# A change to a kernel

A Trainium2 kernel in raw Bass. Each change is traced through the code before it is run; then its result is given, and at the end why.

## The inputs

The reference program's inputs, by name, type and shape:

~~~text
L0_attn_x: float32 [4, 1024, 128]
L0_attn_w_q: float32 [128, 1024]
L0_attn_w_k: float32 [128, 1024]
L0_attn_w_v: float32 [128, 1024]
L0_attn_w_proj: float32 [1024, 128]
L0_attn_b_proj: float32 [128]
L0_attn_ln_gamma: float32 [128]
L0_attn_ln_beta: float32 [128]
L0_ffn_gate_w: float32 [32, 128]
L0_ffn_gate_bias: float32 [32]
L0_ffn_w_gate: float32 [32, 64, 128]
L0_ffn_w_up: float32 [32, 64, 128]
L0_ffn_w_down: float32 [32, 128, 64]
L0_ffn_sh_gate: float32 [128, 128]
L0_ffn_sh_up: float32 [128, 128]
L0_ffn_sh_down: float32 [128, 128]
L1_attn_W_qkv: float32 [128, 384]
L1_attn_b_qkv: float32 [384]
L1_attn_W_out: float32 [128, 128]
L1_attn_b_out: float32 [128]
L1_ffn_Wg: float32 [128, 8]
L1_ffn_bg: float32 [8]
L1_ffn_W1: float32 [8, 128, 512]
L1_ffn_b1: float32 [8, 512]
L1_ffn_W2: float32 [8, 512, 128]
L1_ffn_b2: float32 [8, 128]
L1_ffn_gamma: float32 [128]
L1_ffn_beta: float32 [128]
L2_attn_A_real: float32 [128]
L2_attn_A_imag: float32 [128]
L2_attn_B_real: float32 [128]
L2_attn_B_imag: float32 [128]
L2_attn_C_real: float32 [128]
L2_attn_C_imag: float32 [128]
L2_attn_D: float32 [128]
L2_ffn_w_router: float32 [128, 8]
L2_ffn_b_router: float32 [8]
L2_ffn_w1: float32 [8, 128, 512]
L2_ffn_b1: float32 [8, 512]
L2_ffn_w2: float32 [8, 512, 128]
L2_ffn_b2: float32 [8, 128]
L3_attn_Wq: float32 [128, 256]
L3_attn_bq: float32 [256]
L3_attn_Wk: float32 [128, 256]
L3_attn_bk: float32 [256]
L3_attn_Wv: float32 [128, 256]
L3_attn_bv: float32 [256]
L3_attn_Wg: float32 [128, 256]
L3_attn_bg: float32 [256]
L3_attn_Wo: float32 [256, 128]
L3_attn_bo: float32 [128]
L3_ffn_index_b: int32 [256]
L3_ffn_index_t: int32 [256]
L3_ffn_sw1: float32 [64, 128]
L3_ffn_sb1: float32 [64]
L3_ffn_sw2: float32 [64, 128]
L3_ffn_sb2: float32 [64]
L3_ffn_sw3: float32 [128, 64]
L3_ffn_sb3: float32 [128]
L3_ffn_s_ln_g: float32 [64]
L3_ffn_s_ln_b: float32 [64]
L3_ffn_sg_w: float32 [1, 128]
L3_ffn_sg_b: float32 [1]
L3_ffn_eg_w: float32 [8, 128]
L3_ffn_eg_b: float32 [8]
L3_ffn_exp_bias: float32 [8]
L3_ffn_ew1: float32 [8, 64, 128]
L3_ffn_eb1: float32 [8, 64]
L3_ffn_ew2: float32 [8, 64, 128]
L3_ffn_eb2: float32 [8, 64]
L3_ffn_ew3: float32 [8, 128, 64]
L3_ffn_eb3: float32 [8, 128]
L3_ffn_sel_ln_g: float32 [64]
L3_ffn_sel_ln_b: float32 [64]
~~~

## The kernel

This version passes the check below. Parts that the changes do not touch are left out, as marked.

~~~python
import concourse.bass as bass
from concourse import mybir
from contextlib import ExitStack
F32 = mybir.dt.float32
F16 = mybir.dt.float16
BF16 = mybir.dt.bfloat16
I32 = mybir.dt.int32
U32 = mybir.dt.uint32
ALU = mybir.AluOpType
ACT = mybir.ActivationFunctionType
AX = mybir.AxisListType
P = 128
D = 128
BATCH, SEQ = 4, 1024
TOK = BATCH * SEQ
NT = TOK // P
CH = 512
NCH = TOK // CH
TPC = CH // P
DMA = 16
# ... lines 21 to 30 left out
    def sb(self, name, shape, dt=F32):
        return self.stack.enter_context(self.nc.sbuf_tensor(f"{self.name}_{name}", shape, dt))
    def ps(self, name, shape, dt=F32):
        return self.stack.enter_context(self.nc.psum_tensor(f"{self.name}_{name}", shape, dt))
    def sem(self, name):
        self.sems.append(self.nc.alloc_semaphore(f"{self.name}_{name}"))
        return self.sems[-1]
# ... lines 38 to 41 left out
        self.eng, self.sem, self.n = eng, sem, 0
# ... lines 43 to 50 left out
def make_identity(nc, ident):
    with Stage(nc, "ident") as st:
        cleared, made = st.sem("cleared"), st.sem("made")
# ... lines 54 to 61 left out
def layernorm_stage(nc, ident, x_d, x, xn, xnT):
    NG = 4
    GT = NT // NG
    with Stage(nc, "norm0") as st:
# ... lines 66 to 68 left out
        loaded = [st.sem(f"loaded{g}") for g in range(NG)]
# ... lines 70 to 77 left out
        def _(dve):
            link = Chain(dve, dve_step)
            for g in range(NG):
                c = slice(g * GT, (g + 1) * GT)
                dve.wait_ge(loaded[g], DMA)
                tiles = range(g * GT, (g + 1) * GT)
# ... lines 84 to 116 left out
def wide_attention_stage(nc, ident, xnT, w_q, w_k, w_v, o_d, scale_d, w_d):
# ... lines 118 to 122 left out
    KT = SEQ // P
    QT = qchunk // P
    UPC = QT * heads
    NC = SEQ // qchunk
    U = UPC * NC
    NI = BATCH * groups
    NPROB = 4
# ... lines 130 to 134 left out
    PARTS = ((0, 0), (0, 1), (1, 0))
# ... lines 136 to 139 left out
    with Stage(nc, "attn0") as st:
# ... lines 141 to 146 left out
        prob = st.sb("prob", [P, NPROB, SEQ])
        p_hi, p_lo = (st.sb(n, [P, 2, heads, KT, qchunk], F16) for n in ("p_hi", "p_lo"))
        nmax, sums = st.sb("nmax", [P, 2, U]), st.sb("sums", [P, 2, U])
# ... lines 150 to 155 left out
        score = st.ps("score", [P, 2, SEQ])
        turn = [st.ps(f"turn{n}", [P, KH, P]) for n in range(2)]
        acc = st.ps("acc", [P, CH])
# ... lines 159 to 179 left out
        def _(sp):
            def load_in(i, slot, split_w):
                b, g = i // groups % BATCH, i % groups
                for part in range(2):
                    sp.dma_start(xb[part][:, slot, :], x_all[part][:, bass.ds(b * SEQ, SEQ)]).then_inc(in_loaded[slot], DMA)
                    sp.dma_start(w[part][:, slot, :, :], split_w[part][:, :, bass.ds(g * P, P)]).then_inc(in_loaded[slot], DMA)
            def stack_k(i, slot):
                sp.wait_ge(lo_ready, 4 * i + 2)
                for h in range(heads):
                    for dst, src in zip(k, (hi, lo)):
                        for r in range(2):
                            sp.dma_start(dst[r * HD:(r + 1) * HD, slot, h, :], src[h * HD:(h + 1) * HD, 1, :]).then_inc(stacked[slot], DMA)
            def stack_q(i, slot):
                sp.wait_ge(lo_ready, 4 * i + 4)
                for h in range(heads):
                    for r, src in enumerate((hi, lo)):
                        sp.dma_start(q[r * HD:(r + 1) * HD, slot, h, :], src[h * HD:(h + 1) * HD, 0, :]).then_inc(stacked[slot], DMA)
            def store(i, c):
                s = c % 2
                sp.wait_ge(normed, NC * i + c + 1)
                b, g = i // groups, i % groups
                sp.dma_start(o_d[bass.ds(g, 1), :, bass.ds(b * SEQ + c * qchunk, qchunk)].rearrange("a r t -> (a r) t"), out[:, s, :]
                             ).then_inc(out_stored[s], DMA)
# ... lines 203 to 211 left out
            def body(i, slot, first, final):
# ... lines 213 to 215 left out
                if not final:
                    sp.wait_ge(made, 6 * (i + 1))
                    load_in(i + 2, slot, w_d)
                    if not first:
                        sp.wait_ge(scored, U * i)
# ... lines 221 to 226 left out
            for which, src in enumerate((w_q, w_k, w_v)):
                sp.dma_start(w_in[:, which, :], src).then_inc(w_loaded, DMA)
# ... lines 229 to 231 left out
            for part in range(2):
                sp.dma_start(w_d[part], w_all[part]).then_inc(w_stored, DMA)
# ... lines 234 to 243 left out
            for s in range(2):
                sp.wait_ge(out_stored[s], DMA * NC * NI // 2)
            sp.wait_ge(in_loaded[0], DMA * INS * (NI // 2 + 1))
        @block.tensor
        def _(pe):
            def scores(i, slot, u, first):
                if u == 0:
                    pe.wait_ge(stacked[slot], (i // 2 + 1) * STACKS * DMA)
                if not (first and u < 2):
                    pe.wait_ge(exped, U * i + u - 1)
                c, r = divmod(u, UPC)
                t, h = divmod(r, heads)
                qt = c * QT + t
                for half in range(SEQ // CH):
                    for n in range(NK):
                        last = nc.tensor.matmul(score[:, u % 2, half * CH:(half + 1) * CH],
                                                q[:, slot, h, qt * P:(qt + 1) * P],
                                                k[n][:, slot, h, half * CH:(half + 1) * CH], start=(n == 0), stop=(n == NK - 1))
                last.then_inc(scored, 1)
            def turn_unit(n, u, any_before):
                pe.wait_ge(exped, n + 1)
# ... lines 265 to 287 left out
            def weigh(g, slot, c, tiles, any_before):
                if tiles[0] == 0:
                    pe.wait_ge(split_lo, 2 * UPC * (g + 1))
                    if any_before:
                        pe.wait_ge(normed, g)
                for t in tiles:
                    for n, (vs, ps) in enumerate(((v_hi, p_hi), (v_hi, p_lo), (v_lo, p_hi))):
                        for h in range(heads):
                            last = nc.tensor.matmul(acc[h * HD:(h + 1) * HD, :], vs[:, slot, t, h * HD:(h + 1) * HD],
                                                    ps[:, c % 2, h, t, :], start=(t == 0 and n == 0), stop=(t == KT - 1 and n == 2))
                if tiles[-1] == KT - 1:
                    last.then_inc(weighed, 1)
# ... lines 300 to 345 left out
        def _(act):
            def split(g, c, n, u, any_used):
                t, h = divmod(u % UPC, heads)
                for half in range(2):
                    act.wait_ge(turned, 2 * n + half + 1)
                    if any_used and half == 0:
                        act.wait_ge(weighed, g - 1)
                    nc.scalar.activation(p_hi[:, c % 2, h, half * KH:(half + 1) * KH, t * P:(t + 1) * P], turn[half][:], ACT.Copy,
                                         scale=PROB_SCALE).then_inc(split_hi, 1)
            def body(i, slot, first, final):
                for u in range(U):
                    act.wait_ge(maxed, U * i + u + 1)
                    if not (first and u < NPROB):
                        act.wait_ge(turned, 2 * (U * i + u - NPROB + 1))
                    nc.scalar.activation(prob[:, u % NPROB, :], score[:, u % 2, :], ACT.Exp,
                                         bias=nmax[:, slot, u:u + 1], accum_out=sums[:, slot, u:u + 1]).then_inc(exped, 1)
# ... lines 362 to 366 left out
            def take(i, slot, what, half, any_before):
                n = list(PIECES.values()).index((what, half))
                act.wait_ge(made, 6 * i + n + 1)
                if what == "v":
                    if any_before and half == 0:
                        act.wait_ge(weighed, NC * (i - 1))
# ... lines 373 to 379 left out
            for n, (src, parts, scale) in enumerate(inputs()):
                if n == 1:
                    act.wait_ge(w_loaded, 3 * DMA)
                nc.scalar.activation(parts[0], src, ACT.Copy, scale=scale).then_inc(all_hi, 1)
# ... lines 384 to 388 left out
        def _(dve):
# ... lines 390 to 396 left out
            def maximum(i, slot, u):
                dve.wait_ge(scored, U * i + u + 1)
                nc.vector.tensor_reduce(nmax[:, slot, u:u + 1], score[:, u % 2, :], AX.X, ALU.max, negate=True).then_inc(maxed, 1)
            def invert(g, slot, c):
                dve.wait_ge(exped, UPC * (g + 1))
# ... lines 402 to 407 left out
            def normalise(i, c, any_before):
                g, s = NC * i + c, c % 2
                nth = NC // 2 * i + c // 2
                dve.wait_ge(weighed, g + 1)
# ... lines 412 to 416 left out
            def take_low(i, slot, what, half):
                n = list(PIECES.values()).index((what, half))
                if what == "v":
                    own = (slice(None), slot, slice(half * TPC, (half + 1) * TPC), slice(None))
                    dve.wait_ge(v_hi_ready, 2 * i + half + 1)
                    nc.vector.scalar_tensor_tensor(out=v_lo[own], in0=small[:].rearrange("p (t e) -> p t e", t=TPC), scalar=SCALE[what],
# ... lines 423 to 427 left out
                own = (slice(None), WHICH[what], slice(half * CH, (half + 1) * CH))
                nc.vector.scalar_tensor_tensor(out=lo[own], in0=small[:], scalar=SCALE[what], in1=hi[own],
                                               op0=ALU.mult, op1=ALU.subtract).then_inc(lo_ready, 1)
            def body(i, slot, first, final):
                if first:
                    maximum(i, slot, 0)
                for u in range(U):
                    if u + 1 < U:
                        maximum(i, slot, u + 1)
                    elif not final:
                        maximum(i + 1, 1 - slot, 0)
                    c, r = divmod(u, UPC)
# ... lines 440 to 443 left out
                    if not (first and u == 0):
                        last_c = (u - 1) // UPC
                        split(NC * i + last_c, last_c % NC, U * i + u - 1, (u - 1) % U, not (first and last_c < 2))
# ... lines 447 to 450 left out
            for n, (src, parts, scale) in enumerate(inputs()):
                dve.wait_ge(all_hi, n + 1)
                nc.vector.scalar_tensor_tensor(out=parts[1], in0=src, scalar=scale, in1=parts[0], op0=ALU.mult, op1=ALU.subtract
                                               ).then_inc(all_lo, 1)
            for what, half in PIECES.values():
                take_low(0, 0, what, half)
            iterations(dve, body)
            invert(G - 1, 1, NC - 1)
            normalise(NI - 1, NC - 2, True)
            split(G - 1, NC - 1, U * NI - 1, U - 1, True)
            inv_copy(G - 1, NC - 1)
            normalise(NI - 1, NC - 1, True)
# ... lines 463 to 509 stand in the diff
                body(2 * j + 1, 1, False, False)
                body(2 * j + 2, 0, False, False)
# ... lines 512 to 542 stand in the diff
                        sp.dma_start(dst.rearrange("(g h r) t -> h g r t", h=HG, r=R)[
                                         h, bass.ds(g, 1), :, bass.ds(b * SEQ + half * CH, CH)].rearrange("a r t -> (a r) t"),
                                     out[h * COL + n * R:h * COL + (n + 1) * R, half, :]).then_inc(stored, DMA)
# ... lines 546 to 700 stand in the diff
def output_projection(nc, name, o_d, sums_d, scale, w, bias, residual, s, beside=None):
    KH = o_d.shape[0] // P
    with Stage(nc, name) as st:
        o = st.sb("o", [P, 2, KH, CH])
        wt = st.sb("wt", [P, KH, D])
        bias_b = st.sb("bias_b", [P, D])
        sums = st.sb("sums", [P, 2, KH, CH]) if sums_d is not None else None
        y = st.sb("y", [P, 2, TPC, D]) if residual else None
        acc = st.ps("acc", [P, 2, TPC, D])
# ... lines 710 to 725 left out
        def _(sp):
            if job:
                job.load(sp)
            sp.dma_start(wt[:], w.rearrange("(k p) d -> p k d", p=P)).then_inc(consts, DMA)
            sp.dma_start(bias_b[:], broadcast_rows(bias)).then_inc(consts, DMA)
            def load(i, slot, first):
                if not first:
                    sp.wait_ge(projected, i - 1)
                sp.dma_start(o[:, slot, :, :], o_d.rearrange("(k p) t -> p k t", p=P)[:, :, bass.ds(i * CH, CH)]
                             ).then_inc(o_loaded[slot], DMA)
                if sums_d is not None:
                    sp.dma_start(sums[:, slot, :, :], sums_d.rearrange("(k p) t -> p k t", p=P)[:, :, bass.ds(i * CH, CH)]
                                 ).then_inc(o_loaded[slot], DMA)
            iterations(sp, load)
# ... lines 740 to 780 left out
def combine_stage(nc, name, ident, x, s, s_norm, f_d, f_turned, f_norm, x_out, xn_d, xnT, weight_d=None, place_d=None):
    NG = 4
    GT = NT // NG
    wide = [P, GT, D]
    with Stage(nc, name) as st:
# ... lines 786 to 790 left out
        if picks:
# ... lines 792 to 794 left out
            gathered = [st.sem(f"gathered{g}") for g in range(NG)]
# ... lines 796 to 802 left out
        loaded = [st.sem(f"loaded{g}") for g in range(NG)]
        var_ready, std_ready, f_ready, gated, xn_ready, x_ready = (
            st.sem(n) for n in ("var_ready", "std_ready", "f_ready", "gated", "xn_ready", "x_ready"))
        turned, evacuated, stored = (st.sem(n) for n in ("turned", "evacuated", "stored"))
# ... lines 807 to 820 left out
        def _(sp):
# ... lines 822 to 829 left out
            for g in range(NG):
                if not picks and not f_turned:
                    sp.dma_start(f[:, grp(g), :], rows(f_d)[:, grp(g), :]).then_inc(loaded[g], DMA)
            for g in range(NG):
                if last_stage:
                    sp.wait_ge(x_ready, g + 1)
                    sp.dma_start(rows(x_out)[:, grp(g), :], x[:, grp(g), :]).then_inc(stored, DMA)
                elif xn_d is not None:
                    sp.wait_ge(xn_ready, g + 1)
                    sp.dma_start(rows(xn_d)[:, grp(g), :], s[:, grp(g), :]).then_inc(stored, DMA)
            if last_stage or xn_d is not None:
                sp.wait_ge(stored, DMA * NG)
        @block.vector
        def _(dve):
            link = Chain(dve, dve_step)
            roots = [0]
            def normalise(out, src, norm, eps):
# ... lines 847 to 852 left out
                nc.vector.tensor_scalar(var[:].unsqueeze(2), moments[:, :, 1:2], eps, None, ALU.add).then_inc(var_ready, 1)
# ... lines 854 to 866 left out
            def ahead(g):
                if not picks and not f_turned:
                    dve.wait_ge(loaded[g], DMA)
                if s_norm:
                    link(normalise(s[:, grp(g), :], s[:, grp(g), :], s_norm, s_norm[2]))
                if f_turned:
                    dve.wait_ge(f_tp, g + 1)
                    src = ftp[:]
                else:
                    src = f[:, grp(g), :]
# ... lines 877 to 887 left out
                if f_norm:
                    normalise(f[:, grp(g), :], src, f_norm, f_norm[2]).then_inc(f_ready, 1)
                elif f_turned:
                    nc.vector.tensor_copy(f[:, grp(g), :], src).then_inc(f_ready, 1)
# ... lines 892 to 926 left out
        def _(act):
# ... lines 928 to 932 left out
            def ahead(g):
# ... lines 934 to 938 left out
                else:
                    act.wait_ge(loaded[g], DMA)
# ... lines 941 to 952 left out
def grouped_routing_stage(nc, ident, xnT, w, bias, cT_d):
    E = 32
    PARTS = 3
    with Stage(nc, "route0") as st:
        wr, wT = st.sb("wr", [E, D]), st.sb("wT", [P, E])
        bias_b = st.sb("bias_b", [P, E])
        score, pick, tmp = (st.sb(n, [P, NT, E]) for n in ("score", "pick", "tmp"))
        comb = st.sb("comb", [P, NT, E])
        rest = st.sb("rest", [P, NT, E])
        parts = st.sb("parts", [P, NT, PARTS, E], BF16)
# ... lines 963 to 965 left out
        pair, pair2 = st.sb("pair", [P, NT, 8, 8]), st.sb("pair2", [P, NT, 8, 8])
        before = st.sb("before", [P, 8, 8])
# ... lines 968 to 973 left out
        consts, made, stored = (st.sem(n) for n in ("consts", "made", "stored"))
# ... lines 975 to 1071 left out
def gated_experts_stage(nc, ident, xnT, cT_d, weights, fT):
# ... lines 1073 to 1077 left out
    PARTS = ((0, 0), (0, 1), (1, 0))
    NX = 4
    with Stage(nc, "experts0") as st:
# ... lines 1081 to 1092 left out
        acc = st.ps("acc", [P, CH])
# ... lines 1094 to 1256 left out
class ExpertWeights:
    LOADS = 3
# ... lines 1259 to 1261 left out
        sb = lambda n, width: ctx.enter_context(nc.sbuf_tensor(f"{name}_{n}", [P, width], F32))
        self.w1, self.b1, self.w2 = (sb(n, E * F) for n in ("w1", "b1", "w2"))
    def load(self, sp, loaded):
        w1_d, b1_d, w2_d, _ = self.weights_d
        sp.dma_start(self.w1[:].rearrange("d (e f) -> d e f", e=w1_d.shape[0]), w1_d.rearrange("e d f -> d e f")).then_inc(loaded, DMA)
        sp.dma_start(self.b1[:], broadcast_rows(b1_d.rearrange("e f -> (e f)"))).then_inc(loaded, DMA)
        sp.dma_start(self.w2[:].rearrange("p (k d) -> p k d", d=D), w2_d.rearrange("e (k p) d -> p (e k) d", p=P)).then_inc(loaded, DMA)
class RowScatter:
# ... lines 1270 to 1273 left out
        self.loaded, self.sent, self.weights_in = st.sem("send_loaded"), st.sem("sent"), st.sem("weights_in")
    def load(self, sp):
        sp.dma_start(self.send[:], self.send_d[:]).then_inc(self.loaded, DMA)
        if self.held is None:
            sp.dma_start(self.rows[:], rows(self.xn_d)).then_inc(self.loaded, DMA)
        self.weights.load(sp, self.weights_in)
# ... lines 1280 to 1288 left out
class RowGather:
# ... lines 1290 to 1292 left out
        self.loaded, self.got = st.sem("place_loaded"), st.sem("got")
    def load(self, sp):
        sp.dma_start(self.place[:], self.place_d[:]).then_inc(self.loaded, DMA)
# ... lines 1296 to 1303 left out
def dispatch_stage(nc, name, kind, xnT, w, bias, blocks, xs_d, send_d, place_d, weight_d, expert_d):
# ... lines 1305 to 1310 left out
    with Stage(nc, name) as st:
# ... lines 1312 to 1314 left out
        score, shifted, mask, hot, weight, keep, rank, place, place2 = (
            st.sb(n, full) for n in ("score", "shifted", "mask", "hot", "weight", "keep", "rank", "place", "place2"))
        pair, pair2 = st.sb("pair", [P, NT, E, E]), st.sb("pair2", [P, NT, E, E])
        before = st.sb("before", [P, E, E])
# ... lines 1319 to 1323 left out
        slot, kept, send = (st.sb(n, [P, 2, NT]) for n in ("slot", "kept", "send"))
        wsel = st.sb("wsel", [P, 2, NT])
        send_i, slot_i = st.sb("send_i", [P, 2, NT], I32), st.sb("slot_i", [P, 2, NT], I32)
        first_i, first = st.sb("first_i", [P, blocks], I32), st.sb("first", [P, blocks])
# ... lines 1328 to 1333 left out
        (consts, made, zero_made, zeroed, logits, shifted_ready, exped, dve_step, mask_ready, counted, maps_ready, stored) = (st.sem(n) for n in names)
# ... lines 1335 to 1359 left out
        def _(pe):
            mm = nc.tensor.matmul
# ... lines 1362 to 1461 left out
def sorted_experts_stage(nc, name, ident, blocks, xs_d, expert_d, weights, y_d):
# ... lines 1463 to 1465 left out
    UNROLL = 4
    NL = blocks // UNROLL
    assert blocks % UNROLL == 0 and NL >= 3
    with Stage(nc, name) as st:
# ... lines 1470 to 1482 left out
        stored, loaded = st.sem("stored"), [st.sem(f"loaded{u}") for u in range(UNROLL)]
# ... lines 1484 to 1512 left out
        def _(pe):
            mm = nc.tensor.matmul
# ... lines 1515 to 1603 left out
def project_l1(nc, xnT, w_qkv, b_qkv, q_d, k_d, v_d):
    HEADS, HD, GROUP = 16, 8, 4
    with Stage(nc, "proj1") as st:
        w, b_col, bv_b = st.sb("w", [P, 3 * D]), st.sb("b_col", [P, 2]), st.sb("bv_b", [P, D])
        full, rest = st.sb("full", [P, 2, CH]), st.sb("rest", [P, 2, CH])
        part = [st.sb(f"part{n}", [P, 2, TOK], BF16) for n in range(3)]
        v = st.sb("v", [P, NT, D])
        ps = st.ps("ps", [P, 4, CH])
        consts, made, full_ready, step, parts_ready, v_ready, stored = (
# ... lines 1613 to 1794 left out
def linear_attention_stage(nc, ident, xnT, Wq, bq, Wk, bk, Wv, bv, Wg, bg, Wo, bo, s):
# ... lines 1796 to 1800 left out
    with Stage(nc, "linattn") as st:
# ... lines 1802 to 1810 left out
        sc, prob, probT = (st.sb(n, [P, BATCH, P]) for n in ("sc", "prob", "probT"))
        nmax, total = st.sb("nmax", [P, BATCH]), st.sb("total", [P, BATCH])
# ... lines 1813 to 1836 left out
        def _(sp):
            def load(n, slot):
                sp.dma_start(xc[:, slot, :, :], xnT.rearrange("d (b t) -> d b t", b=BATCH)[:, :, bass.ds(n % NCHUNK * P, P)]
                             ).then_inc(x_loaded[slot], DMA)
# ... lines 1841 to 1862 left out
        def _(pe):
            mm = nc.tensor.matmul
# ... lines 1865 to 1964 left out
        def _(dve):
# ... lines 1966 to 1976 left out
            def body(n, slot, first, final):
                link = Chain(dve, step)
                STEPS = 4
# ... lines 1980 to 2018 left out
def shared_ffn_stage(nc, ident, xnT, sw1, sb1, sw2, sb2, sw3, sb3, ln_g, ln_b, f_d):
    H = 64
    wide = [P, TPC, H]
    with Stage(nc, "shared") as st:
# ... lines 2023 to 2040 left out
        x_loaded, stored = [st.sem(f"x_loaded{s}") for s in range(2)], st.sem("stored")
# ... lines 2042 to 2073 left out
        def _(pe):
            mm = nc.tensor.matmul
# ... lines 2076 to 2103 left out
        def _(act):
# ... lines 2105 to 2110 left out
            def copy_out(i, slot):
                act.wait_ge(out_ready, i + 1)
                nc.scalar.activation(y[:, bass.ds(i * TPC, TPC), :], out[:, slot, :, :], ACT.Copy).then_inc(out_copied, 1)
# ... lines 2114 to 2126 left out
        def _(dve):
            V = nc.vector
            dve.wait_ge(consts, NCONST * DMA)
            def body(i, slot, first, final):
                STEPS = 9
# ... lines 2132 to 2148 left out
                V.tensor_tensor(zs, zs, beta[:].unsqueeze(1).to_broadcast(wide), ALU.add).then_inc(z_ready, 1)
            iterations(dve, body)
def routed_ffn_stage(nc, ident, xn_d, f_d, index_b, index_t, sg_w, sg_b, eg_w, eg_b, exp_bias, ew1, eb1, ew2, eb2, ew3, eb3,
                     ln_g, ln_b):
    M = index_b.shape[0] // P
# ... lines 2154 to 2156 left out
    with Stage(nc, "routed") as st:
        ib, it = st.sb("ib", [P, M], I32), st.sb("it", [P, M], I32)
        fb, ft, neg = (st.sb(n, [P, M]) for n in ("fb", "ft", "neg"))
        row = st.sb("row", [P, M], I32)
# ... lines 2161 to 2168 left out
        before = st.sb("before", [P, E, E])
# ... lines 2170 to 2172 left out
        pair, pair2 = st.sb("pair", [P, M, E, E]), st.sb("pair2", [P, M, E, E])
# ... lines 2174 to 2179 left out
        score = st.ps("score", [P, M, E + 1])
# ... lines 2181 to 2184 left out
        (consts, made, idx_loaded, row_ready, gathered, turned, copied, scored, sig_done, step, two_ready, two_done, projected,
         silu_done, var_ready, std_ready, z_ready, out_ready, old_loaded, new_ready, stored) = (st.sem(n) for n in names)
# ... lines 2187 to 2191 left out
        def _(sp):
            for m in range(M):
                for dst, src in ((ib, index_b), (it, index_t)):
                    sp.dma_start(dst[:, m:m + 1], column(src[m * P:(m + 1) * P])).then_inc(idx_loaded, DMA)
            for dst, src in ((raw[:, 0, :, :], ew1.rearrange("(k e) h d -> (e h) k d", e=2)),
# ... lines 2197 to 2202 left out
                sp.dma_start(dst, src).then_inc(consts, DMA)
        @block.gpsimd
        def _(pool):
# ... lines 2206 to 2216 left out
            for m in range(M):
                pool.indirect_dma_start(out=f_d[:, :], out_offset=at(m), in_=new[:, m, :], in_offset=None).then_inc(stored, DMA)
            pool.wait_ge(stored, DMA * M)
        @block.tensor
        def _(pe):
            mm = nc.tensor.matmul
# ... lines 2223 to 2242 left out
            last.then_inc(scored, 1)
# ... lines 2244 to 2264 left out
        def _(act):
# ... lines 2266 to 2271 left out
            act.wait_ge(scored, 1)
            nc.scalar.activation(sc[:], score[:], ACT.Sigmoid).then_inc(sig_done, 1)
# ... lines 2274 to 2276 left out
            nc.scalar.activation(two[:], two[:], ACT.Exp).then_inc(two_done, 1)
# ... lines 2278 to 2284 left out
        def _(dve):
# ... lines 2286 to 2294 left out
            V.tensor_copy(row[:], fb[:]).then_inc(row_ready, 1)
# ... lines 2296 to 2314 left out
            V.tensor_tensor(two[:], two[:], over(red[:].unsqueeze(2), [P, M, 2]), ALU.subtract).then_inc(two_ready, 1)
# ... lines 2316 to 2341 left out
def recurrent_block_kernel(nc, a, out):
    def scratch(name, shape, dt=F32):
        return nc.dram_tensor(name, shape, dt).ap()
    def inputs(prefix, names):
        return [a[prefix + n] for n in names.split()]
    xn = scratch("xn", [TOK, D])
    f = scratch("f", [TOK, D])
    cT = scratch("cT", [96, TOK], BF16)
    BLOCKS = 2 * TOK // P + 8
    sorted_x, sorted_y = scratch("sorted_x", [BLOCKS * P, D]), scratch("sorted_y", [BLOCKS * P, D])
    send, place = scratch("send", [P, 2, NT], I32), scratch("place", [P, 2, NT], I32)
    pick_weight, owner = scratch("pick_weight", [P, 2, NT]), scratch("owner", [1, BLOCKS], I32)
    with ExitStack() as ctx:
        ident = ctx.enter_context(nc.sbuf_tensor("identity", [P, P], F32))
# ... lines 2356 to 2365 left out
        o0 = scratch("o0", [8, P, TOK])
        wide_attention_stage(nc, ident, xnT, *inputs("L0_attn_", "w_q w_k w_v"), o0, scratch("inv0", [2, 8, P]),
                             scratch("w0", [2, P, 3, SEQ], F16))
        output_projection(nc, "out0", o0.rearrange("g r t -> (g r) t"), None, None, a["L0_attn_w_proj"], a["L0_attn_b_proj"], True, s)
        grouped_routing_stage(nc, ident, xnT, a["L0_ffn_gate_w"], a["L0_ffn_gate_bias"], cT)
        with ExitStack() as held:
            fT = held.enter_context(nc.sbuf_tensor("fT", [P, TOK], F32))
            gated_experts_stage(nc, ident, xnT, cT, inputs("L0_ffn_", "w_gate w_up w_down sh_gate sh_up sh_down"), fT)
            combine_stage(nc, "mix0", ident, x, s, (a["L0_attn_ln_gamma"], a["L0_attn_ln_beta"], 1e-6), fT, True, None, None, None, xnT)
        q1, k1 = scratch("q1", [3, P, TOK], BF16), scratch("k1", [3, P, TOK], BF16)
        v1, o1, sums1 = scratch("v1", [4, TOK, 32]), scratch("o1", [P, TOK]), scratch("sums1", [P, TOK])
        dispatch(1, "top2", BLOCKS, "Wg bg")
# ... lines 2378 to 2384 stand in the diff
            picked = [held.enter_context(nc.sbuf_tensor(f"picked{j}", [P, NT, D], F32)) for j in range(2)]
            output_projection(nc, "out1", o1, sums1, D ** -0.5, a["L1_attn_W_out"], a["L1_attn_b_out"], False, s,
                              lambda st: RowGather(st, sorted_y, place, picked))
            combine_stage(nc, "mix1", ident, x, s, None, picked, False, (a["L1_ffn_gamma"], a["L1_ffn_beta"], 1e-5), None, xn, xnT,
                          pick_weight)
        ROOM = 5 * TOK // 4 // P
        dispatch(2, "capacity", ROOM, "w_router b_router")
        with ExitStack() as held:
            weights = ExpertWeights(held, nc, "experts2", inputs("L2_ffn_", "w1 b1 w2 b2"))
            ssm_stage(nc, ident, xnT, *inputs("L2_attn_", "A_real A_imag B_real B_imag C_real C_imag D"), s,
# ... lines 2395 to 2402 left out
def kernel(**inputs):
# ... lines 2404 to 2409 left out
    for name, value in inputs.items():
# ... lines 2411 to 2413 left out
    out = nc.dram_tensor("out", (BATCH, SEQ, D), F32, kind="ExternalOutput").ap()
    recurrent_block_kernel(nc, args, out)
    return _run(nc, [arrays], core_ids=[0]).results[0]["out"]
~~~

## The check

Each version is built for the chip and then run in the instruction-level simulator with its race detector on. The run must end, and the outputs must be finite and agree with the reference within bounds. A version can fail by a data race, a semaphore race, a deadlock, NaN or inf, wrong values, a read of memory that it has not written, or a refusal by the build. The simulator fills memory that was never written with NaN and refuses most reads of bytes that still belong to an earlier tile. The race detector takes semaphore waits and drains, with what follows from them, as order. Queue order serves between TensorE's matmuls and transposes, except in the row-tile case below; on another engine it does not order a compute instruction's write after an earlier compute instruction's read, whatever the distance. It also counts as data races, when nothing orders them, two engines on one PSUM bank and 32-partition quadrant, reads included; two matmuls from different row tiles of one tiling mode into one bank and quadrant; and two Pool instructions in which different Q7 cores both read or both write the same 16 partitions, the cores being counted from each operand's start partition. A wait on an engine's compute instruction covers its earlier compute instructions. Most reads of SBUF or PSUM bytes last written under another tensor's name are refused, padding included.

## Change 1, to the kernel above

~~~diff
--- before.py
+++ after.py
@@ -463,47 +463,48 @@
 def narrow_attention_stage(nc, ident, q_d, k_d, v_d, o_d, l_d, max_d, beside):
     HEADS, R = 16, 8
     HG = 4
+    PAIR = 2
+    NP = HG // PAIR
     COL = P // HG
     NG = HEADS // HG
     Q_PARTS, K_PARTS = (0, 0, 1, 1, 0, 2), (0, 1, 0, 1, 2, 0)
     STACK = len(Q_PARTS) * R
-    SHIFT = 64
+    ROWS = P // PAIR
     NI = BATCH * NG
-    QT, KT = SEQ // P, SEQ // P
+    KT = SEQ // P
     NQ = SEQ // CH
-    PAIRS = NQ * KT
-    U = 2 * PAIRS
-    ITEMS = HG * QT * 2
-    NPROB = 8
-    NPEEK = 3
-    AHEAD = 6
-    PER_PAIR = ITEMS // PAIRS
-    assert U % NPROB == 0 and NI % 2 == 0
+    STEPS = NQ * KT
+    U = STEPS * NP
+    TILES = U * PAIR
+    NPROB = 4 * HG
+    RING = 3
+    NPEEK = 2
+    LEAD = 10
+    HALF_ITEMS = U // NQ
+    BLK = 32
+    assert NI % 2 == 0 and NP == 2 and NQ == 2 and TILES % NPROB == 0 and HG * TPC <= BLK
     with Stage(nc, "attn1") as st:
-        qm, km = st.sb("qm", [P, 2, HG, SEQ], BF16), st.sb("km", [P, 2, HG, SEQ], BF16)
-        qe, ke = st.sb("qe", [P, 2, HG, SEQ], BF16), st.sb("ke", [P, 2, HG, SEQ], BF16)
+        qe, ke = st.sb("qe", [P, 2, NP, SEQ], BF16), st.sb("ke", [P, 2, NP, SEQ], BF16)
         v = st.sb("v", [P, 2, KT, HG, COL])
-        prob = st.sb("prob", [P, NPROB, 2, CH])
-        half_max = st.sb("half_max", [P, ITEMS // 2, 2])
-        nmax = st.sb("nmax", [P, ITEMS // 2])
-        nmaxT = st.sb("nmaxT", [ITEMS // 2, P], BF16)
+        prob = st.sb("prob", [P, NPROB, CH])
+        half_max = st.sb("half_max", [P, 2, HG, KT])
+        nmax, nmaxT = st.sb("nmax", [P, NQ, BLK], BF16), st.sb("nmaxT", [P, NQ, BLK], BF16)
         out = st.sb("out", [P, NQ, CH])
         job = beside(st)
-        peek = st.ps("peek", [P, NPEEK, CH])
-        score = st.ps("score", [P, 2, 2, CH])
+        peek = st.ps("peek", [P, NPEEK, PAIR, CH])
+        score = st.ps("score", [P, RING, CH])
         acc = st.ps("acc", [P, CH])
-        loaded_m, loaded_e, shift_in = ([st.sem(f"{n}{s}") for s in range(2)] for n in ("loaded_m", "loaded_e", "shift_in"))
-        shift_out, stored = st.sem("shift_out"), st.sem("stored")
-        first_zeroed, ke_zeroed, row_set = (st.sem(n) for n in ("first_zeroed", "ke_zeroed", "row_set"))
-        zeroed, peeked, maxed, merged, scored, exped, weighed, read_out, max_ready = (
-            st.sem(n) for n in ("zeroed", "peeked", "maxed", "merged", "scored", "exped", "weighed", "read_out", "max_ready"))
+        loaded, v_loaded, shift_in = ([st.sem(f"{n}{s}") for s in range(2)] for n in ("loaded", "v_loaded", "shift_in"))
+        shift_out, stored, cleared = st.sem("shift_out"), st.sem("stored"), st.sem("cleared")
+        peeked, maxed, merged, max_ready, scored, exped, weighed, read_out = (
+            st.sem(n) for n in ("peeked", "maxed", "merged", "max_ready", "scored", "exped", "weighed", "read_out"))
         block = st.block()
-        LOADS_M, LOADS_E = 2 * len(Q_PARTS), 2 * len(Q_PARTS) + HG
+        LOADS = 2 * len(Q_PARTS) * PAIR
+        SHIFTS = PAIR
         STORES = 2 * HG
-        MSTEPS = ITEMS + 1
-        def peek_items(i, u):
-            first = (u + AHEAD) % U // 2 * PER_PAIR
-            return i + (1 if u < U - AHEAD else 2), range(first, first + 1) if u % 2 == 0 else range(first + 1, first + PER_PAIR)
+        BLOCKS = P // BLK
+        def item_beside(i, slot, k):
+            return (i + 1, 1 - slot, k - LEAD) if k >= LEAD else (i, slot, k - LEAD + U)
         def iterations(eng, body):
             body(0, 0, True, False)
             with eng.Fori(0, (NI - 2) // 2) as j:
@@ -512,31 +513,33 @@
             body(NI - 1, 1, False, True)
         @block.sync
         def _(sp):
-            def load_stack(dst, src, order, i, slot, sem):
-                b, g = i // NG % BATCH, i % NG
-                for blk, part in enumerate(order):
-                    sp.dma_start(dst[blk * R:(blk + 1) * R, slot, :, :],
-                                 src[part][bass.ds(g * HG * R, HG * R), bass.ds(b * SEQ, SEQ)].rearrange("(h r) t -> r h t", r=R)
-                                 ).then_inc(sem, DMA)
-            def load_m(i, slot):
-                load_stack(qm, q_d, Q_PARTS, i, slot, loaded_m[slot])
-                load_stack(km, k_d, K_PARTS, i, slot, loaded_m[slot])
-            def load_e(i, slot):
+            def load(i, slot):
                 b, g = i // NG, i % NG
-                load_stack(qe, q_d, Q_PARTS, i, slot, loaded_e[slot])
-                load_stack(ke, k_d, K_PARTS, i, slot, loaded_e[slot])
+                for dst, src, order in ((qe, q_d, Q_PARTS), (ke, k_d, K_PARTS)):
+                    for blk, part in enumerate(order):
+                        parts = src[part][bass.ds(g * HG * R, HG * R), bass.ds(b * SEQ, SEQ)].rearrange("(m n r) t -> n r m t", n=PAIR, r=R)
+                        for n in range(PAIR):
+                            sp.dma_start(dst[n * ROWS + blk * R:n * ROWS + (blk + 1) * R, slot, :, :], parts[n]).then_inc(loaded[slot], DMA)
+            def load_v(i, slot):
+                b, g = i // NG, i % NG
                 for h in range(HG):
                     sp.dma_start(v[:, slot, :, h, 0:R],
                                  v_d[bass.ds(g, 1), bass.ds(b * SEQ, SEQ), h * R:(h + 1) * R].rearrange("a (t p) e -> p (a t) e", p=P)
-                                 ).then_inc(loaded_e[slot], DMA)
-            def shift(i, slot):
-                sp.wait_ge(max_ready, i + 1)
-                sp.dma_start(max_d[slot], nmaxT[:]).then_inc(shift_out, DMA)
-                sp.wait_ge(shift_out, DMA * (i + 1))
-                sp.dma_start(qe[SHIFT:SHIFT + 1, slot, :, :],
-                             max_d[slot].rearrange("(a h t) p -> a h (t p)", a=1, h=HG)).then_inc(shift_in[slot], DMA)
-            def store(i, half):
+                                 ).then_inc(v_loaded[slot], DMA)
+            def shift(i, slot, c):
+                sp.wait_ge(max_ready, NQ * i + c + 1)
+                for j in range(BLOCKS):
+                    sp.dma_start(max_d[slot, c].rearrange("a (j q) -> a j q", j=BLOCKS)[:, j, :],
+                                 nmaxT[j * BLK:j * BLK + HG * TPC, c, :]).then_inc(shift_out, DMA)
+                sp.wait_ge(shift_out, DMA * BLOCKS * (NQ * i + c + 1))
+                for n in range(PAIR):
+                    row = n * ROWS + STACK
+                    sp.dma_start(qe[row:row + 1, slot, :, c * CH:(c + 1) * CH],
+                                 max_d[slot, c].rearrange("(a m n t) q -> n a m (t q)", a=1, m=NP, n=PAIR)[n]).then_inc(shift_in[slot], DMA)
+            def store(i, half, any_before):
                 b, g = i // NG, i % NG
+                if any_before:
+                    sp.wait_ge(stored, DMA * STORES * (NQ * i + half))
                 sp.wait_ge(read_out, NQ * i + half + 1)
                 for n, dst in enumerate((o_d, l_d)):
                     for h in range(HG):
@@ -546,155 +549,139 @@
             def body(i, slot, first, final):
                 if not final:
                     if not first:
-                        sp.wait_ge(weighed, PAIRS * i)
-                    load_e(i + 1, 1 - slot)
-                    sp.wait_ge(peeked, MSTEPS * (i + 1))
-                    load_m(i + 2, slot)
+                        sp.wait_ge(scored, U * i)
+                    load(i + 1, 1 - slot)
+                    if not first:
+                        sp.wait_ge(weighed, STEPS * i)
+                    load_v(i + 1, 1 - slot)
                 if not first:
-                    store(i - 1, 1)
-                store(i, 0)
+                    store(i - 1, 1, True)
+                shift(i, slot, 1)
+                store(i, 0, not first)
                 if not final:
-                    shift(i + 1, 1 - slot)
-            sp.wait_ge(first_zeroed, 2)
-            load_m(0, 0)
-            sp.wait_ge(zeroed, 4)
-            sp.wait_ge(ke_zeroed, 1)
-            load_e(0, 0)
-            load_m(1, 1)
+                    shift(i + 1, 1 - slot, 0)
+            sp.wait_ge(cleared, 5)
+            load(0, 0)
+            load_v(0, 0)
             job.load(sp)
-            shift(0, 0)
+            shift(0, 0, 0)
             iterations(sp, body)
-            store(NI - 1, 1)
+            store(NI - 1, 1, True)
             sp.wait_ge(stored, DMA * STORES * NQ * NI)
-            sp.wait_ge(loaded_m[0], DMA * LOADS_M * (NI // 2 + 1))
         @block.gpsimd
         def _(pool):
-            nc.gpsimd.memset(qe[:], 0.0).then_inc(zeroed, 1)
-            nc.gpsimd.memset(ke[:], 0.0).then_inc(ke_zeroed, 1)
-            nc.gpsimd.memset(v[:], 1.0).then_inc(zeroed, 1)
-            for t in (qm, km):
-                nc.gpsimd.memset(t[:, 1, :, :], 0.0).then_inc(zeroed, 1)
+            for n in range(PAIR):
+                row = n * ROWS + ROWS // 2
+                nc.gpsimd.memset(ke[row:row + ROWS // 2, :, :, :], 1.0).then_inc(cleared, 1)
+            pool.wait_ge(cleared, PAIR)
+            nc.gpsimd.memset(v[:], 1.0).then_inc(cleared, 1)
+            for c in range(NQ):
+                nc.gpsimd.memset(nmax[:, c, :], 0.0).then_inc(cleared, 1)
             job.run(pool)
         @block.tensor
         def _(pe):
             mm = nc.tensor.matmul
-            def peek_step(i, slot, k, first):
-                if k == 0:
-                    pe.wait_ge(loaded_m[slot], DMA * LOADS_M * (i // 2 + 1))
-                    if not first:
-                        pe.wait_ge(max_ready, i)
-                elif k == ITEMS:
-                    pe.wait_ge(merged, i + 1)
-                    nc.tensor.transpose(peek[0:ITEMS // 2, 0, 0:P], nmax[:], ident[:]).then_inc(peeked, 1)
-                    return
-                elif k >= NPEEK:
-                    pe.wait_ge(maxed, ITEMS * i + k - NPEEK + 1)
-                h, t, half = k // (2 * QT), k // 2 % QT, k % 2
-                mm(peek[:, k % NPEEK, :], qm[:, slot, h, t * P:(t + 1) * P], km[:, slot, h, half * CH:(half + 1) * CH],
-                   start=True, stop=True).then_inc(peeked, 1)
-            def score_unit(i, slot, u, first):
-                pair, hp = u // 2, u % 2
-                half, t = pair // KT, pair % KT
-                if u == 0:
-                    pe.wait_ge(loaded_e[slot], DMA * LOADS_E * (i // 2 + 1))
-                    pe.wait_ge(shift_in[slot], DMA * (i // 2 + 1))
-                if not (first and u < 2):
-                    pe.wait_ge(exped, U * i + u - 1)
-                for n in range(2):
-                    h = 2 * hp + n
-                    last = mm(score[:, u % 2, n, :], ke[:, slot, h, t * P:(t + 1) * P], qe[:, slot, h, half * CH:(half + 1) * CH],
+            def look(i, slot, m, first):
+                c, pair, t, half = m // HALF_ITEMS, m // KT % NP, m // HALF_ITEMS * TPC + m % KT // 2, m % 2
+                if m == 0:
+                    pe.wait_ge(loaded[slot], DMA * LOADS * (i // 2 + 1))
+                if not (first and m < NPEEK):
+                    pe.wait_ge(maxed, U * i + m - NPEEK + 1)
+                for n in range(PAIR):
+                    r = slice(n * ROWS, n * ROWS + STACK)
+                    last = mm(peek[:, m % NPEEK, n, :], qe[r, slot, pair, t * P:(t + 1) * P], ke[r, slot, pair, half * CH:(half + 1) * CH],
+                              start=True, stop=True)
+                last.then_inc(peeked, 1)
+            def scores(i, slot, k, first):
+                s, pair = divmod(k, NP)
+                c, t = divmod(s, KT)
+                if s % KT == 0 and pair == 0:
+                    pe.wait_ge(shift_in[slot], DMA * SHIFTS * (NQ * (i // 2) + c + 1))
+                if not (first and k < 1):
+                    pe.wait_ge(exped, TILES * i + max(PAIR * k - RING + 2, 0))
+                for n in range(PAIR):
+                    r = slice(n * ROWS, n * ROWS + STACK + 1)
+                    last = mm(score[:, (PAIR * k + n) % RING, :], ke[r, slot, pair, t * P:(t + 1) * P], qe[r, slot, pair, c * CH:(c + 1) * CH],
                               start=True, stop=True)
                 last.then_inc(scored, 1)
-            def weigh(i, slot, pair, first):
-                half, t = pair // KT, pair % KT
-                pe.wait_ge(exped, U * i + 2 * pair + 2)
-                if t == 0 and not (first and half == 0):
-                    pe.wait_ge(read_out, NQ * i + half)
+            def weigh(i, slot, s, first):
+                c, t = divmod(s, KT)
+                pe.wait_ge(exped, TILES * i + HG * (s + 1))
+                if s == 0:
+                    pe.wait_ge(v_loaded[slot], DMA * HG * (i // 2 + 1))
+                if t == 0 and not (first and c == 0):
+                    pe.wait_ge(read_out, NQ * i + c)
                 for h in range(HG):
-                    last = mm(acc[h * COL:(h + 1) * COL, :], v[:, slot, t, h, :],
-                              prob[:, (2 * pair + h // 2) % NPROB, h % 2, :], start=(t == 0), stop=(t == KT - 1))
+                    last = mm(acc[h * COL:(h + 1) * COL, :], v[:, slot, t, h, :], prob[:, (HG * s + h) % NPROB, :],
+                              start=(t == 0), stop=(t == KT - 1))
                 last.then_inc(weighed, 1)
             def body(i, slot, first, final):
-                for u in range(U):
-                    n, items = peek_items(i, u)
-                    items = [] if final else items
-                    peek_slot = 1 - slot if u < U - AHEAD else slot
-                    if u == U - AHEAD and not final:
-                        peek_step(i + 1, 1 - slot, ITEMS, False)
-                    elif not final:
-                        peek_step(n, peek_slot, items[0], False)
-                    if u + 1 < U:
-                        score_unit(i, slot, u + 1, first)
-                    elif not final:
-                        score_unit(i + 1, 1 - slot, 0, False)
-                    if u == U - AHEAD and not final:
-                        peek_step(n, peek_slot, items[0], False)
-                    for k in items[1:]:
-                        peek_step(n, peek_slot, k, False)
-                    if u % 2 and u >= 3:
-                        weigh(i, slot, (u - 3) // 2, first)
-                    elif u % 2 and not first:
-                        weigh(i - 1, 1 - slot, PAIRS - 1, False)
-            pe.wait_ge(first_zeroed, 2)
-            for k in range(ITEMS + 1):
-                peek_step(0, 0, k, True)
-            pe.wait_ge(row_set, 1)
-            for k in range(AHEAD // 2 * PER_PAIR):
-                peek_step(1, 1, k, False)
-            score_unit(0, 0, 0, True)
+                for s in range(STEPS):
+                    for p in range(NP):
+                        n, n_slot, m = item_beside(i, slot, NP * s + p)
+                        if not (final and n_slot != slot):
+                            look(n, n_slot, m, False)
+                        if s + 1 < STEPS:
+                            scores(i, slot, NP * (s + 1) + p, first)
+                        elif not final:
+                            scores(i + 1, 1 - slot, p, False)
+                    weigh(i, slot, s, first)
+            for m in range(U - LEAD):
+                look(0, 0, m, True)
+            for p in range(NP):
+                scores(0, 0, p, True)
             iterations(pe, body)
-            weigh(NI - 1, 1, PAIRS - 1, False)
         @block.scalar
         def _(act):
             def read(i, half, any_before):
-                act.wait_ge(weighed, PAIRS * i + (half + 1) * KT)
+                act.wait_ge(weighed, STEPS * i + (half + 1) * KT)
                 if any_before:
-                    act.wait_ge(stored, DMA * STORES * (NQ * i + half))
+                    act.wait_ge(stored, DMA * STORES * (NQ * i + half - 1))
                 nc.scalar.activation(out[:, half, :], acc[:], ACT.Copy).then_inc(read_out, 1)
             def body(i, slot, first, final):
-                for u in range(U):
-                    act.wait_ge(scored, U * i + u + 1)
-                    if not (first and u < NPROB):
-                        act.wait_ge(weighed, PAIRS * i + (u - NPROB) // 2 + 1)
-                    nc.scalar.activation(prob[:, u % NPROB, :, :], score[:, u % 2, :, :], ACT.Exp).then_inc(exped, 1)
-                    if u == 2 and not first:
+                for n in range(TILES):
+                    act.wait_ge(scored, U * i + n // PAIR + 1)
+                    if not (first and n < NPROB):
+                        act.wait_ge(weighed, STEPS * i + (n - NPROB) // HG + 1)
+                    nc.scalar.activation(prob[:, n % NPROB, :], score[:, n % RING, :], ACT.Exp).then_inc(exped, 1)
+                    if n == PAIR - 1 and not first:
                         read(i - 1, 1, True)
-                    if u == 2 * KT + 2:
+                    if n == TILES // 2 + PAIR - 1:
                         read(i, 0, not first)
             iterations(act, body)
             read(NI - 1, 1, True)
         @block.vector
         def _(dve):
             V = nc.vector
-            def peek_step(i, k):
-                dve.wait_ge(peeked, MSTEPS * i + k + 1)
-                V.tensor_reduce(half_max[:, k // 2, k % 2:k % 2 + 1], peek[:, k % NPEEK, :], AX.X, ALU.max, negate=True
+            def maximum(i, m):
+                c, pair, t, half = m // HALF_ITEMS, m // KT % NP, m // HALF_ITEMS * TPC + m % KT // 2, m % 2
+                dve.wait_ge(peeked, U * i + m + 1)
+                V.tensor_reduce(half_max[:, half, PAIR * pair:PAIR * (pair + 1), t], peek[:, m % NPEEK, :, :], AX.X, ALU.max, negate=True
                                 ).then_inc(maxed, 1)
-            def merge(i, any_before):
-                dve.wait_ge(maxed, ITEMS * (i + 1))
-                V.tensor_tensor(nmax[:].unsqueeze(2), half_max[:, :, 0:1], half_max[:, :, 1:2], ALU.min).then_inc(merged, 1)
-                dve.wait_ge(peeked, MSTEPS * (i + 1))
+            def merge(i, c, any_before):
+                tiles = slice(c * TPC, (c + 1) * TPC)
+                dve.wait_ge(maxed, U * i + (c + 1) * HALF_ITEMS)
+                V.tensor_tensor(nmax[:, c, 0:HG * TPC].rearrange("p (h t) -> p h t", h=HG), half_max[:, 0, :, tiles], half_max[:, 1, :, tiles],
+                                ALU.min).then_inc(merged, 1)
+                dve.wait_ge(merged, NQ * i + c + 1)
                 if any_before:
-                    dve.wait_ge(shift_out, DMA * i)
-                V.tensor_copy(nmaxT[:], peek[0:ITEMS // 2, 0, 0:P]).then_inc(max_ready, 1)
+                    dve.wait_ge(shift_out, DMA * BLOCKS * (NQ * (i - 1) + c + 1))
+                V.transpose(nmaxT[:, c, :], nmax[:, c, :]).then_inc(max_ready, 1)
             def body(i, slot, first, final):
-                if final:
-                    return
-                for u in range(U):
-                    if u == U - AHEAD:
-                        merge(i + 1, True)
-                    n, items = peek_items(i, u)
-                    for k in items:
-                        peek_step(n, k)
-            for t in (qm, km):
-                V.memset(t[:, 0, :, :], 0.0).then_inc(first_zeroed, 1)
-            for k in range(ITEMS):
-                peek_step(0, k)
-            dve.wait_ge(ke_zeroed, 1)
-            V.memset(ke[SHIFT:SHIFT + 1, :, :, :], 1.0).then_inc(row_set, 1)
-            merge(0, False)
-            for k in range(AHEAD // 2 * PER_PAIR):
-                peek_step(1, k)
+                for k in range(U):
+                    n, n_slot, m = item_beside(i, slot, k)
+                    if final and n_slot != slot:
+                        return
+                    maximum(n, m)
+                    if m == U - 1:
+                        merge(n, 1, not first)
+                    elif m == HALF_ITEMS - 1:
+                        merge(n, 0, True)
+            dve.wait_ge(cleared, 5)
+            for m in range(U - LEAD):
+                maximum(0, m)
+                if m == HALF_ITEMS - 1:
+                    merge(0, 0, False)
             iterations(dve, body)
 def broadcast_rows(vec, n=P):
     return vec.partition_broadcast(n)
@@ -2378,7 +2365,7 @@
         project_l1(nc, xnT, a["L1_attn_W_qkv"], a["L1_attn_b_qkv"], q1, k1, v1)
         with ExitStack() as held:
             weights = ExpertWeights(held, nc, "experts1", inputs("L1_ffn_", "W1 b1 W2 b2"))
-            narrow_attention_stage(nc, ident, q1, k1, v1, o1, sums1, scratch("max1", [2, 32, P], BF16),
+            narrow_attention_stage(nc, ident, q1, k1, v1, o1, sums1, scratch("max1", [2, 2, 16, P], BF16),
                                    lambda st: RowScatter(st, s, None, send, sorted_x, weights))
             sorted_experts(1, BLOCKS, weights)
         with ExitStack() as held:
~~~

### Trace

1. Hunks in order.
- Constants: PAIR=2, NP=2, ROWS=64, STACK=48, STEPS=16, U=32, TILES=64, NPROB=16, RING=3, NPEEK=2, LEAD=10, HALF_ITEMS=16, BLK=32, NI=16.
- Buffers: qm and km go; qe and ke shrink; half_max, nmax, nmaxT are reshaped. PSUM holds peek [P,2,2,512], score [P,3,512], acc.
- Semaphores: loaded, v_loaded, shift_in, shift_out, cleared, max_ready and the counters.
- SP: load, load_v, shift per query half, serialised store.
- Pool: memsets of ke rows, v, nmax.
- PE: look, scores, weigh. ACT: one exp per 512-wide tile. DVE: maximum, merge with a block transpose.
- The caller: max1 becomes [2,2,16,P].

2. Space. PSUM takes 4+3+1 banks, exactly 8. In SBUF qm, km, qe and ke took 64 KiB per partition; qe and ke now take 16 KiB. prob stays at 32 KiB. Both fit.

3. Load shapes. `"(m n r) t -> n r m t"` on 32 rows gives m=2, n=2, r=8; `parts[n]` is [8,2,1024], as is the destination. There are 2·6·2=24 DMAs, which is LOADS. Head h=2·pair+n. Rows 0–47 and 64–111 receive data.

4. Is every row that is read written? `scores` reads 49 rows from 0 or 64. Row 48 or 112 of ke comes from the Pool memset of 32–63 or 96–127; row 48 or 112 of qe comes from `shift`. `look` reads 48 rows. Rows 49–63 are never read. The loads follow `sp.wait_ge(cleared, 5)`, and PE follows `loaded`, so the ones are ordered before the matmuls. v's ones reach PE through v_loaded, and nmax's zeros reach DVE through its own cleared wait.

5. Pool cores. The two ke memsets touch disjoint partitions. The v memset gives 32–47 to another core than the first memset did, but `pool.wait_ge(cleared, PAIR)` stands between. v and nmax both start at partition 0. The body of `job.run` is left out.

6. peek. Bank pair m%2 was last read by maximum m-2; the wait `U * i + m - NPEEK + 1` is U·i+m-1, which counts that reduction. At m=0 of item 1 it asks for 31, so maximum (0,30) is done. Each bank (m%2, n) is always written from row tile n, so the row tiles never share a peek bank.

7. score ring: can row tiles meet in one bank? Tile T=2k+n lies in bank T%3, so T and T-3 come from different row tiles. At k=5 the wait is 64i+9, so tiles 0–8 are exped; tiles 10 and 11 reuse the banks of 7 and 8. At k=1 the wait is 1: tile 3 reuses bank 0 of tile 0. TILES%3 is 1, so the item boundary needs checking: tile 63 sits in bank 0 and the next item's tile 0 also in bank 0. `max(PAIR * k - RING + 2, 0)` gives 0 there, so all 64 exps are waited for. k=1 then asks one more; tile 2 goes to bank 2, last held by tile 62. The ACT exp itself waited for scored, so both write-write and read-write order hold.

8. prob. Tile n=4s+h uses slot n%16. At n=0 of item i the wait is 16i-3, which counts weigh 12 of the previous item, the last reader of slots 0–3. At n=63 it is 16i+12, weigh 11. `weigh` waits for exped 4(s+1).

9. Maximum and merge indices. m=0..15 gives c=0, pairs 0 and 1, t=0..3, both key halves; m=16..31 gives t=4..7. The reduction's output [P,2] is two heads. `merge` waits maxed U·i+16(c+1), equal to the reductions issued.

10. DVE write after read. Do later maxima overwrite half_max under merge's read? `dve.wait_ge(merged, NQ * i + c + 1)` waits for that very read. Does a later tensor_tensor overwrite nmax under the transpose? The next use of the same c follows the other c's merged wait, and that instruction is later in the queue, so the earlier transpose is covered. The transpose into nmaxT waits for shift_out of (i-1,c), whose DMAs read the old bytes.

11. Transpose layout. The Trainium skill's VectorE page states that this transpose works in separate 32×32 blocks. nmaxT[32j+x] then holds column x of queries 32j..32j+31. `shift` sends 16 rows of block j into [:, j, :], 4 DMAs, all waited for before the read back. Row (h t) split as `(a m n t)` with [n] gives [1,2,512], matching the qe row slice. The values belong to the right heads and queries.

12. Could a c=1 shift fill the count awaited for c=0 on shift_in? The skill's DMA page warns that increments of two DMAs in flight can mix. shift(i,1) needs max_ready 2i+2, hence look(i,31), issued by PE in body i at k=9. PE has already passed scores(i,0), which waits for c=0. Likewise shift(i+2,0) needs look(i+2), after scores(i,16) waited for c=1. The same chain orders the reuse of max_d[slot,c]. The counts cannot mix.

13. Reloads. load(i+1) overwrites the slot of item i-1 after scored U·i, which covers those scores and earlier looks. load_v follows weighed 16i. Row 48 of that slot is rewritten later still.

14. Output. read(i,half) waits for 2i+half-1 stores; the previous user of out[:,half] is store number 2i+half-2, so it is complete. `store` waits for every earlier store, so the stored counts are unambiguous. acc: weigh at t=0 waits for read_out 2i+c.

15. scores(i,0) needs shift(i,0), which SP issues after store(i-1,0); that needs the read at n=33, which needs weigh 7, issued before. scores(i,1) needs only exp tile 0 of item i; ACT's read(i-1,1) follows tile 1 and needs weigh(i-1,15), next on PE. shift(i,1) follows store(i-1,1), whose read needs that and stores issued earlier. scores(i,16) then finds c=1 supplied by look 31 at k=9. At s=7, scores(i,17) wants exped 33, met before ACT stops at n=33 for weigh 7. No cycle closes.

16. Edges. The prologue does m=0..21 on PE and DVE, body 0 continues at 22, and the final body stops both at k=10. Sixteen loads serve sixteen items, so removing the loaded_m tail wait leaves no load pending.

17. Operands. K of 48 or 49 starts at partition 0 or 64, M is 128, N is 512, one bank each. The transpose is SBUF to SBUF in bf16 with both dims multiples of 32. Negated maxima were rounded to bf16 before too, and the rounding cancels in the later division by sums.

18. Weighing: no fault was found. The riskiest access is the score ring shared by alternating row tiles across an item of 64 tiles; `pe.wait_ge(exped, TILES * i + max(PAIR * k - RING + 2, 0))` closes it. The remaining doubt is the builder's view of the transpose and of the 49-row tiles. The forecast is a pass.

Verdict before the run: it passes the check (chance of passing: 84 in 100).

### Result

The version passed the check.

## Why change 1 passed

A near version failed with a semaphore race:

~~~text
SemaphoreRace: Activation (I-10767) waits for semaphore $110 attn1_stored >= 128, which can be met by SP (I-8270) (incremented it to 16), SP (I-8271) (incremented it to 32), SP (I-8272) (incremented it to 48), SP (I-8273) (incremented it to 64), SP (I-8274) (incremented it to 80), SP (I-8275) (incremented it to 96), SP (I-8276) (incremented it to 112), SP (I-8277) (incremented it to 128) and also by SP (I-8410) (incremented it to 144), SP (I-8415) (incremented it to 160), SP (I-8420) (incremented it to 176), SP (I-8425) (incremented it to 192), SP (I-8426) (incremented it to 208), SP (I-8427) (incremented it to 224), SP (I-8428) (incremented it to 240), SP (I-8429) (incremented it to 256): o [cut]
~~~

From that version to this one:

~~~diff
--- before.py
+++ after.py
@@ -537,6 +537,8 @@
                     sp.dma_start(qe[row:row + 1, slot, :, c * CH:(c + 1) * CH],
                                  max_d[slot, c].rearrange("(a m n t) q -> n a m (t q)", a=1, m=NP, n=PAIR)[n]).then_inc(shift_in[slot], DMA)
-            def store(i, half):
+            def store(i, half, any_before):
                 b, g = i // NG, i % NG
+                if any_before:
+                    sp.wait_ge(stored, DMA * STORES * (NQ * i + half))
                 sp.wait_ge(read_out, NQ * i + half + 1)
                 for n, dst in enumerate((o_d, l_d)):
@@ -554,7 +556,7 @@
                     load_v(i + 1, 1 - slot)
                 if not first:
-                    store(i - 1, 1)
+                    store(i - 1, 1, True)
                 shift(i, slot, 1)
-                store(i, 0)
+                store(i, 0, not first)
                 if not final:
                     shift(i + 1, 1 - slot, 0)
@@ -565,5 +567,5 @@
             shift(0, 0, 0)
             iterations(sp, body)
-            store(NI - 1, 1)
+            store(NI - 1, 1, True)
             sp.wait_ge(stored, DMA * STORES * NQ * NI)
         @block.gpsimd
~~~

The output path could most easily have broken. The earlier kernel's ACT waited for `DMA * STORES * (NQ * i + half)`, every store issued so far, so no second store could add to the count. The change waits for one store fewer, `NQ * i + half - 1`, which lets a newer store be in flight during that wait.

The near version ran exactly that. STORES is 8, so a store adds 128 to `stored`. The wait `attn1_stored >= 128` belongs to `read(1, 0)`: 128·(2+0-1). I-8270 to I-8277 raise the count to 128 and are likely `store(0, 0)`; the group from I-8410 to I-8429, reaching 256, is likely `store(0, 1)`. No wait on `stored` made SP know the first's count before issuing the second, and nothing made SP issue the second only after ACT's wait, so that wait could be met by the first's increments and also by the second's.

Here `sp.wait_ge(stored, DMA * STORES * (NQ * i + half))` stands before the DMAs of every store but the first, `store(0, 0)`. `store(0, 1)` issues only after 128 has arrived, so only `store(0, 0)` can meet ACT's wait. The rule is in the message, and the Trainium skill's DMA page states it too: two DMAs in flight on one semaphore can fill each other's count.

On a chip. No chip run of this version is shown, and a pass in the simulator leaves that open.

The trace in hindsight. The forecast was right. Step 14 decided it: ACT asks for 2i+half-1 stores, the last earlier user of that half of `out` is store number 2i+half-2, and SP's wait for every earlier store keeps the count unambiguous. The near version's run bears this out. Step 18 ranked the `score` ring as riskiest; its arithmetic holds (k=5 waits for 64i+9, and at an item's start for all 64 tiles).

The result settles step 18's doubts about the builder's view of the transpose and the 49-row tiles, for build and simulator. Step 5 left the body of `job.run` open, as it is not printed.

To carry over. When a wait on a shared DMA semaphore is loosened to let one more store be in flight, check that the issuing queue waits for the earlier stores' full count before starting the next, or starts the next only after the loosened wait has passed; otherwise the newer store's increments can meet the older wait.
